# Differential attention, routed experts, selective state-space scan and a sign network

A Trainium2 kernel in Tile, and a series of changes to it. Each change is traced through the code, then its result is given.

The residual stream stays in SBUF as `acc`, and each sublayer adds its result there after a layer norm whose output is transposed into `xnT` or `xT`. In attention, `project_qk` writes queries and keys, split into a rounded part and a remainder, to DRAM scratch; `load` brings them back into a ring of `kcs` tiles and four `qsts` tiles, a first pass finds each query's maximum, and a second pass computes the exponentials and accumulates values in `av`. A list named `beside`, sorted by time, threads projections, loads and first-pass steps between the second-pass steps, and the tensor engine keeps the written order inside `tc.manual_schedule`. Semaphores between engines and slot releases are generated from the tiles' accesses. The experts, the scan with its DRAM-broadcast rows, and the sign network follow with pooled tiles and PSUM accumulation groups.

## The inputs

The reference program's inputs, by name, type and shape:

~~~text
L0_attn_x: float32 [2, 2048, 256]
L0_attn_w_attn: float32 [256, 768]
L0_attn_w_proj: float32 [256, 256]
L0_attn_lambda_q1: float32 [8]
L0_attn_lambda_q2: float32 [8]
L0_attn_lambda_k1: float32 [8]
L0_attn_lambda_k2: float32 [8]
L0_attn_gamma: float32 [16]
L0_ffn_gate_w: float32 [8, 256]
L0_ffn_beta: float32 [8]
L0_ffn_gate_proj_w: float32 [8, 256, 512]
L0_ffn_up_proj_w: float32 [8, 256, 512]
L0_ffn_down_proj_w: float32 [8, 512, 256]
L0_ffn_shared_gate_w: float32 [1, 256, 512]
L0_ffn_shared_up_w: float32 [1, 256, 512]
L0_ffn_shared_down_w: float32 [1, 512, 256]
L1_attn_in_proj_w: float32 [1024, 256]
L1_attn_conv_w: float32 [512, 1, 4]
L1_attn_conv_b: float32 [512]
L1_attn_x_proj_w: float32 [48, 512]
L1_attn_dt_proj_w: float32 [512, 16]
L1_attn_dt_proj_b: float32 [512]
L1_attn_A_log: float32 [512, 16]
L1_attn_D_skip: float32 [512]
L1_attn_out_proj_w: float32 [256, 512]
L1_ffn_k0: bool [512, 1024]
L1_ffn_k1: bool [1024, 1024]
L1_ffn_k2: bool [1024, 256]
L1_ffn_s0: float32 []
L1_ffn_s1: float32 []
L1_ffn_s2: float32 []
~~~

## The kernel

This version passes the check below.

~~~python
import math
from contextlib import ExitStack
import concourse.bass as bass
import concourse.tile as tile
from concourse import mybir
from concourse.masks import make_identity
from concourse._compat import with_exitstack
F32 = mybir.dt.float32
F32R = mybir.dt.float32r
BF16 = mybir.dt.bfloat16
U8 = mybir.dt.uint8
AF = mybir.ActivationFunctionType
ALU = mybir.AluOpType
AX = mybir.AxisListType
PSUM = bass.MemoryType.PSUM
DRAM = bass.MemoryType.DRAM
P = 128
EPS = 1e-5
LAMBDA_INIT = 0.8 - 0.6 * math.exp(-0.3 * (1 - 1))
MASKED = -(2.0**100)
def new(pool, shape, name, dtype=F32, **kw):
    return pool.tile(shape, dtype, name=name, tag=name, **kw)
def interleave(*sequences):
    order = []
    for k, steps in enumerate(sequences):
        n = len(steps)
        order += [((i + 0.5) / n, k, step) for i, step in enumerate(steps)]
    for _, _, step in sorted(order, key=lambda x: x[:2]):
        step()
@with_exitstack
def block_kernel(ctx: ExitStack, tc: tile.TileContext, t: dict, out: bass.AP):
    nc = tc.nc
    x = t["L0_attn_x"]
    B, S, C = x.shape
    NT = B * S
    NTILE = NT // P
    NBLK = NT // 512
    KC = C // P
    x_t = x.flatten_outer_dims().rearrange("(n p) c -> p n c", p=P)
    out_t = out.flatten_outer_dims().rearrange("(n p) c -> p n c", p=P)
    const = ctx.enter_context(tc.tile_pool(name="const", bufs=1))
    ident = new(const, [P, P], "ident")
    make_identity(nc, ident)
    eps = new(const, [P, 1], "eps")
    nc.gpsimd.memset(eps, EPS)
    accp = ctx.enter_context(tc.tile_pool(name="acc", bufs=1))
    acc = new(accp, [P, NTILE, C], "acc")
    for n in range(NBLK):
        eng = nc.sync if n % 2 == 0 else nc.scalar
        eng.dma_start(acc[:, 4 * n : 4 * n + 4, :], x_t[:, 4 * n : 4 * n + 4, :])
    stat = ctx.enter_context(tc.tile_pool(name="stat", bufs=1))
    mv = new(stat, [P, NTILE, 2], "mv")
    rstd = new(stat, [P, NTILE], "rstd")
    work = ctx.enter_context(tc.tile_pool(name="work", bufs=3))
    def layernorm_stats(n0, n1):
        for n in range(n0, n1):
            st = new(work, [P, nc.vector.BN_STATS_DIM], "bnst")
            nc.vector.bn_stats(st, acc[:, n, :])
            nc.vector.bn_aggr(mv[:, n, :], st)
        nc.scalar.activation(rstd[:, n0:n1], mv[:, n0:n1, 1], AF.Sqrt, bias=eps)
        nc.vector.reciprocal(rstd[:, n0:n1], rstd[:, n0:n1])
    def normalised_transpose(blk, dst, psum_pool, tag):
        xns = []
        for i in range(4):
            n = 4 * blk + i
            xn = new(work, [P, C], "xn", bufs=4)
            nc.vector.tensor_scalar(
                xn, acc[:, n, :], mv[:, n, 0:1], rstd[:, n : n + 1], ALU.subtract, ALU.mult
            )
            xns.append(xn)
        for k in range(KC):
            tp = new(psum_pool, [P, 512], tag)
            for i in range(4):
                nc.tensor.transpose(tp[:, i * P : (i + 1) * P], xns[i][:, k * P : (k + 1) * P], ident)
            if k % 2 == 0:
                nc.scalar.copy(dst[:, k, :], tp)
            else:
                nc.vector.tensor_copy(dst[:, k, :], tp)
    layer0 = ExitStack()
    xp = layer0.enter_context(tc.tile_pool(name="xnT", bufs=1))
    xnT = new(xp, [P, KC, NT], "xnT")
    with tc.tile_pool(name="ps_ln", bufs=4, space=PSUM) as ps:
        step = NTILE // 4
        for q in range(4):
            layernorm_stats(q * step, (q + 1) * step)
            for blk in range(q * step // 4, (q + 1) * step // 4):
                normalised_transpose(blk, xnT[:, :, blk * 512 : (blk + 1) * 512], ps, "tp")
    attention(tc, t, x, acc, xnT, ident, eps)
    w1p = ctx.enter_context(tc.tile_pool(name="w1", bufs=1, side="right"))
    w1 = load_layer1(tc, t, w1p)
    experts(tc, t, acc, xnT)
    layer0.close()
    step = NTILE // 4
    for q in range(4):
        layernorm_stats(q * step, (q + 1) * step)
    layer1(tc, t, B, S, acc, ident, w1, normalised_transpose, out_t)
def attention(tc, t, x, acc, xnT, ident, eps):
    nc = tc.nc
    B, S, C = x.shape
    KC = C // P
    NS = S // P
    NTB = S // 512
    HD = 8
    NG = C // (4 * HD)
    NH = NG * 2
    DV = 2 * HD
    NRING = 11
    R = 4 * HD
    with ExitStack() as ctx:
        wp = ctx.enter_context(tc.tile_pool(name="at_w", bufs=1))
        wqk = new(wp, [P, KC, 2 * C], "wqk")
        wv = new(wp, [P, KC, C], "wv")
        wo = new(wp, [P, KC, C], "wo")
        w_attn = t["L0_attn_w_attn"].rearrange("(k p) e -> p k e", p=P)
        nc.sync.dma_start(wqk, w_attn[:, :, : 2 * C])
        nc.scalar.dma_start(wv, w_attn[:, :, 2 * C :])
        nc.scalar.dma_start(wo, t["L0_attn_w_proj"].rearrange("(k p) e -> p k e", p=P))
        with tc.tile_pool(name="at_wl", bufs=1) as wl:
            gam = new(wl, [P, 1], "gam")
            nc.sync.dma_start(gam, t["gamma_rows"])
            for k in range(KC):
                nc.vector.tensor_scalar(
                    wo[:, k, :], wo[:, k, :], gam, 1.0 - LAMBDA_INIT, ALU.mult, ALU.mult
                )
            lv = new(wl, [P, 4, HD], "lv")
            for i, name in enumerate(("q1", "k1", "q2", "k2")):
                nc.sync.dma_start(lv[:, i, :], t[f"L0_attn_lambda_{name}"].partition_broadcast(P))
            lp = new(wl, [P, 2, HD], "lp")
            nc.vector.tensor_tensor(lp, lv[:, 0::2, :], lv[:, 1::2, :], ALU.mult)
            ls = new(wl, [P, 2], "ls")
            nc.vector.tensor_reduce(ls, lp, AX.X, ALU.add)
            nc.scalar.activation(ls, ls, AF.Exp)
            neglam = new(wp, [P, 1], "neglam")
            nc.vector.tensor_tensor(neglam, ls[:, 1:2], ls[:, 0:1], ALU.subtract)
            nc.vector.tensor_scalar(neglam, neglam, LAMBDA_INIT, None, ALU.subtract)
        identb = new(wp, [P, P], "identb", BF16)
        nc.vector.tensor_copy(identb, ident)
        mask_ts = new(wp, [P, P], "mask_ts", BF16)
        nc.gpsimd.memset(mask_ts, 0.0)
        nc.gpsimd.affine_select(
            out=mask_ts,
            in_=mask_ts,
            compare_op=ALU.is_ge,
            fill=MASKED,
            base=0,
            pattern=[[-1, P]],
            channel_multiplier=1,
        )
        halves = new(wp, [P, 2, 2, P], "halves", BF16)
        for i, m in enumerate((identb, mask_ts)):
            for half in range(2):
                for head in range(2):
                    nc.sync.dma_start(
                        halves[64 * head : 64 * head + 64, i, half, :],
                        m[64 * half : 64 * half + 64, :],
                    )
        kcs, qsts = [], []
        for i in range(NRING):
            kc = new(wp, [P, 2, 512], f"kc{i}", F32R)
            for r in (R, 64 + R):
                (nc.gpsimd if i % 2 else nc.vector).memset(kc[r : r + 2].bitcast(F32), 1.0)
            kcs.append(kc)
        for i in range(4):
            qst = new(wp, [P, 2, 512], f"qst{i}", F32R)
            for r in (R, 64 + R):
                nc.gpsimd.memset(qst[r : r + 1].bitcast(F32), 0.0)
            qsts.append(qst)
        dp = ctx.enter_context(tc.tile_pool(name="at_d", bufs=1, space=DRAM))
        sp = ctx.enter_context(tc.tile_pool(name="at_s", bufs=2))
        ps1 = ctx.enter_context(tc.tile_pool(name="at_ps1", bufs=2, space=PSUM))
        ps2 = ctx.enter_context(tc.tile_pool(name="at_ps2", bufs=3, space=PSUM))
        psa = ctx.enter_context(tc.tile_pool(name="at_psa", bufs=1, space=PSUM))
        av = new(psa, [P, 512], "av")
        nc.vector.memset(av, 0.0)
        scratch = {
            (n, b): new(dp, [2 * NH, *dims, S], f"{n}d{b}")
            for n, dims in (("q", (HD, 2)), ("k", (2, HD)))
            for b in range(B)
        }
        def project_qk(b, T):
            cols = slice(b * S + T * 512, b * S + (T + 1) * 512)
            heads = P // HD
            def one(n, e):
                scale = 1.0 / HD if n == "q" else 1.0
                off = C if n == "k" else 0
                pt = new(ps1, [P, 2, 512], "s1")[:, 0]
                for k in range(KC):
                    nc.tensor.matmul(
                        pt,
                        wqk[:, k, off + e * P : off + (e + 1) * P],
                        xnT[:, k, cols],
                        start=(k == 0),
                        stop=(k == KC - 1),
                    )
                parts = new(sp, [P, 2, 512], "parts", F32R)
                nc.scalar.activation(parts[:, 0], pt, AF.Copy, scale=scale)
                nc.vector.scalar_tensor_tensor(
                    parts[:, 1], pt, scale, parts[:, 0].bitcast(F32), ALU.mult, ALU.subtract
                )
                dst = scratch[n, b][e * heads : (e + 1) * heads, :, :, T * 512 : (T + 1) * 512]
                for part in range(2):
                    d = dst[:, :, part] if n == "q" else dst[:, part]
                    nc.sync.dma_start(d, parts[:, part].bitcast(F32))
            return [lambda n=n, e=e: one(n, e) for e in range(KC) for n in "kq"]
        vas = {}
        def project_v(b, T):
            def one(i):
                if i == 0:
                    vas[b, T] = new(sp, [P, 4, NH, DV + 1], "va", bufs=NTB + 1)
                    nc.gpsimd.memset(vas[b, T][:, :, :, DV : DV + 1], 1.0)
                n = b * NS + 4 * T + i
                pt = new(ps1, [P, 2, 512], "s1")[:, 0]
                for k in range(KC):
                    nc.tensor.matmul(
                        pt[:, :C],
                        xnT[:, k, n * P : (n + 1) * P],
                        wv[:, k, :],
                        start=(k == 0),
                        stop=(k == KC - 1),
                    )
                nc.scalar.copy(
                    vas[b, T][:, i, :, 0:DV], pt[:, :C].rearrange("p (h d) -> p h d", d=DV)
                )
            return [lambda i=i: one(i) for i in range(4)]
        def load(grp):
            b, T, g = grp["b"], grp["T"], grp["g"]
            for c in grp["k"] + [grp["q"]]:
                for u, last in users[id(c)]:
                    assert u["at"] >= grp["at"] or u.get("through", -1) >= last
            for j in range(4):
                pair, r = j // 2, 64 * (j % 2)
                kd, qd = scratch["k", b][4 * g + j], scratch["q", b][4 * g + j]
                qd = qd[..., T * 512 : (T + 1) * 512].rearrange("d c n -> (d c) n")
                nc.sync.dma_start(
                    grp["q"][r : r + R, pair].bitcast(F32),
                    qd[None].to_broadcast([2, 2 * HD, 512]),
                )
                kd = kd.rearrange("a d n -> (a d) n")[:, None]
                for ch in range(T + 1):
                    nc.sync.dma_start(
                        grp["k"][ch][r : r + R, pair].bitcast(F32),
                        kd[:, :, ch * 512 : (ch + 1) * 512].to_broadcast([2 * HD, 2, 512]),
                    )
            grp["mpart"] = new(sp, [P, 4, 4, NTB], "mpart")
        def first_pass(grp):
            T = grp["T"]
            pts = {}
            def scores(tt, ch, pair, i):
                last = ch == T
                width = (tt + 1) * P if last else 512
                if i:
                    pts[pair] = new(ps1, [P, 2, 512], "s1")
                pt = pts[pair]
                r = 64 * i
                nc.tensor.matmul(
                    pt[:, i, :width],
                    grp["q"][r : r + R + 1, pair, tt * P : (tt + 1) * P],
                    grp["k"][ch][r : r + R + 1, pair, :width],
                    start=True,
                    stop=not last,
                )
                if i:
                    return
                if last:
                    for half in range(2):
                        for head in range(2):
                            h = slice(64 * head, 64 * head + 64)
                            nc.tensor.matmul(
                                pt[:, head, tt * P : width],
                                halves[h, 0, half, :],
                                halves[h, 1, half, :],
                                start=False,
                                stop=half == 1,
                            )
                nc.vector.tensor_reduce(
                    grp["mpart"][:, tt, 2 * pair : 2 * pair + 2, ch : ch + 1],
                    pt[:, :, :width],
                    AX.X,
                    ALU.max,
                )
            def reduce():
                grp["mneg"] = new(sp, [P, 4, 4], "mneg")
                nc.vector.tensor_reduce(
                    grp["mneg"], grp["mpart"][:, :, :, : T + 1], AX.X, ALU.max, negate=True
                )
            def turn():
                pt = new(ps1, [P, 2, 512], "s1")[:, 0]
                for tt in range(4):
                    nc.tensor.matmul(
                        pt[0:4, tt * P : (tt + 1) * P],
                        grp["mneg"][:, tt, :],
                        ident,
                        start=True,
                        stop=True,
                    )
                mrow = new(sp, [4, 512], "mrow", F32R)
                nc.scalar.copy(mrow, pt[0:4])
                for j in range(4):
                    r = 64 * (j % 2) + R + 1
                    nc.sync.dma_start(
                        grp["q"][r : r + 1, j // 2].bitcast(F32), mrow[j : j + 1].bitcast(F32)
                    )
            steps = [
                lambda tt=tt, ch=ch, pair=pair, i=i: scores(tt, ch, pair, i)
                for ch in range(T + 1)
                for tt in range(4)
                for pair in range(2)
                for i in (1, 0)
            ]
            return steps, [reduce, turn]
        def second_pass(grp):
            b, T, g = grp["b"], grp["T"], grp["g"]
            nst = 4 * T + 4
            def score(st, j):
                lo = max(0, st - 4 * T) * P
                if (g, st, j) == (0, 0, 0):
                    grp["out"]["ao"] = new(sp, [P, 4, NH, DV], "ao")
                if j == 0:
                    grp[st] = new(sp, [P, 4, 512], "pr")
                pr = grp[st]
                r, pair = 64 * (j % 2), j // 2
                pt = new(ps2, [P, 512], "s2")
                nc.tensor.matmul(
                    pt[:, lo:],
                    grp["k"][st // 4][r : r + R + 2, pair, (st % 4) * P : (st % 4 + 1) * P],
                    grp["q"][r : r + R + 2, pair, lo:],
                    start=True,
                    stop=True,
                )
                nc.scalar.activation(pr[:, j, lo:], pt[:, lo:], AF.Exp)
                if st >= 4 * T:
                    block = pr[:, j, lo : lo + P]
                    nc.gpsimd.affine_select(
                        out=block,
                        in_=block,
                        compare_op=ALU.is_ge,
                        fill=0.0,
                        base=0,
                        pattern=[[1, P]],
                        channel_multiplier=-1,
                    )
            def values(st):
                lo = max(0, st - 4 * T) * P
                pr = grp.pop(st)
                grp["through"] = st
                for j in range(4):
                    nc.tensor.matmul(
                        av[32 * j : 32 * j + DV + 1, lo:],
                        vas[b, st // 4][:, st % 4, 2 * g + j // 2, :],
                        pr[:, j, lo:],
                        start=(st == 0),
                        stop=(st == nst - 1),
                    )
            def copy():
                grp["avs"] = new(sp, [P, 512], "avs", bufs=1)
                nc.scalar.copy(grp["avs"], av)
            def turn():
                pt = new(ps1, [P, 2, 512], "s1")[:, 0]
                for tt in range(4):
                    nc.tensor.transpose(
                        pt[:, tt * P : (tt + 1) * P], grp["avs"][:, tt * P : (tt + 1) * P], ident
                    )
                pt = pt.rearrange("p (t j d) -> p t j d", t=4, j=4)
                r = new(sp, [P, 4, 4, 1], "r")
                nc.vector.reciprocal(r, pt[:, :, :, DV : DV + 1])
                nc.vector.tensor_scalar(r[:, :, 1::2, :], r[:, :, 1::2, :], neglam, None, ALU.mult)
                n = new(sp, [P, 4, 4, DV], "n")
                nc.vector.tensor_tensor(
                    n, pt[:, :, :, 0:DV], r.to_broadcast([P, 4, 4, DV]), ALU.mult
                )
                nc.gpsimd.tensor_tensor(
                    grp["out"]["ao"][:, :, 2 * g : 2 * g + 2, :], n[:, :, 0::2, :], n[:, :, 1::2, :], ALU.add
                )
            return nst, score, values, copy, turn
        def project_out(b, T, out):
            def scale():
                ao = out["ao"]
                sq = new(sp, [P, 4 * NH, DV], "sq", bufs=1)
                a = ao.rearrange("p n h d -> p (n h) d")
                nc.gpsimd.tensor_tensor(sq, a, a, ALU.mult)
                ms = new(sp, [P, 4 * NH], "ms", bufs=1)
                nc.vector.tensor_reduce(ms, sq, AX.X, ALU.add)
                nc.scalar.activation(ms, ms, AF.Sqrt, bias=eps, scale=1.0 / DV)
                nc.vector.reciprocal(ms, ms)
                nc.gpsimd.tensor_tensor(
                    a, a, ms[:, :, None].to_broadcast([P, 4 * NH, DV]), ALU.mult
                )
            oTs = {}
            def turn(i):
                pt = new(ps1, [P, 2, 512], "s1")
                for k in range(KC):
                    nc.tensor.transpose(
                        pt[:, 0, k * P : (k + 1) * P],
                        out["ao"][:, i].rearrange("p h d -> p (h d)")[:, k * P : (k + 1) * P],
                        ident,
                    )
                oTs[i] = new(sp, [P, KC * P], "oT")
                nc.scalar.copy(oTs[i], pt[:, 0, : KC * P])
            def project(i):
                pt = new(ps1, [P, 2, 512], "s1")[:, 0]
                for k in range(KC):
                    nc.tensor.matmul(
                        pt[:, :C],
                        oTs[i][:, k * P : (k + 1) * P],
                        wo[:, k, :],
                        start=(k == 0),
                        stop=(k == KC - 1),
                    )
                n = b * NS + 4 * T + i
                nc.vector.tensor_tensor(acc[:, n, :], acc[:, n, :], pt[:, :C], ALU.add)
            steps = [scale]
            for i in range(4):
                steps += [lambda i=i: turn(i), lambda i=i: project(i)]
            return steps
        LEAD, FETCH = 3, 2
        groups, at = [], 0
        for b in range(B):
            for T in range(NTB):
                for g in range(NG):
                    groups.append(dict(b=b, T=T, g=g, at=at, n=4 * T + 4))
                    at += 4 * T + 4
        users = {}
        beside = []
        def place(begin, end, steps):
            for i, step in enumerate(steps):
                beside.append((begin + (end - begin) * i / len(steps), len(beside), step))
        ring = 0
        for i, grp in enumerate(groups):
            end = grp["at"] - LEAD
            begin = groups[i - 1]["at"] - LEAD if i else end - grp["n"]
            grp["q"] = qsts[i % 4]
            grp["k"] = [kcs[(ring + c) % NRING] for c in range(grp["T"] + 1)]
            ring += grp["T"] + 1
            for c, tile_ in enumerate(grp["k"]):
                users.setdefault(id(tile_), []).append((grp, 4 * c + 3))
            users.setdefault(id(grp["q"]), []).append((grp, grp["n"] - 1))
            place(begin - FETCH, begin - FETCH, [lambda grp=grp: load(grp)])
            steps, turned = first_pass(grp)
            place(begin, end, steps)
            place(end - 0.01, end + 0.5, turned)
            if grp["g"] == 0:
                b, T = grp["b"], grp["T"]
                grp["out"] = {}
                before = project_qk(b, T) + project_v(b, T)
                place(begin - FETCH - 2 - 2 * len(before), begin - FETCH - 2, before)
            else:
                grp["out"] = groups[i - 1]["out"]
            if grp["g"] == NG - 1:
                end = grp["at"] + grp["n"]
                place(end + 5, end + 14, project_out(grp["b"], grp["T"], grp["out"]))
        beside.sort(key=lambda x: x[:2])
        def until(time):
            while beside and beside[0][0] <= time:
                beside.pop(0)[2]()
        with tc.manual_schedule(engines={mybir.EngineType.PE}):
            tail = None
            for grp in groups:
                nst, score, values, copy, turn = second_pass(grp)
                for st in range(nst):
                    for j in range(4):
                        until(grp["at"] + st + j / 4 + 0.01)
                        score(st, j)
                        if j == 2:
                            if st:
                                values(st - 1)
                            elif tail is not None:
                                tail[0]()
                        if (st, j) == (1, 2) and tail is not None:
                            tail[1]()
                            tail = None
                def last(values=values, copy=copy, nst=nst):
                    values(nst - 1)
                    copy()
                tail = last, turn
            tail[0]()
            tail[1]()
            until(math.inf)
def experts(tc, t, acc, xnT):
    nc = tc.nc
    KC, NT = xnT.shape[1], xnT.shape[2]
    NTILE, NBLK = NT // P, NT // 512
    E, C, M = t["L0_ffn_gate_proj_w"].shape
    MC = M // P
    with ExitStack() as ctx:
        rp = ctx.enter_context(tc.tile_pool(name="ex_r", bufs=1))
        wp = ctx.enter_context(tc.tile_pool(name="ex_w", bufs=2))
        hp = ctx.enter_context(tc.tile_pool(name="ex_h", bufs=2))
        ps = ctx.enter_context(tc.tile_pool(name="ex_ps", bufs=2, space=PSUM))
        def load(e):
            if e < E:
                srcs = [t[f"L0_ffn_{n}_proj_w"][e] for n in ("gate", "up", "down")]
            else:
                srcs = [t[f"L0_ffn_shared_{n}_w"][0] for n in ("gate", "up", "down")]
            wg = new(wp, [P, KC, M], "wg")
            wu = new(wp, [P, KC, M], "wu")
            wd = new(wp, [P, MC, C], "wd")
            for w, src in zip((wg, wu, wd), srcs):
                nc.sync.dma_start(w, src.rearrange("(k p) m -> p k m", p=P))
            return wg, wu, wd
        gw = new(rp, [P, KC, E], "gw")
        nc.sync.dma_start(gw, t["gate_wT"].rearrange("(k p) e -> p k e", p=P))
        beta = new(rp, [P, E], "beta")
        nc.sync.dma_start(beta, t["L0_ffn_beta"].partition_broadcast(P))
        loaded = load(0)
        pl = new(ps, [P, NTILE, E], "g")
        for n in range(NTILE):
            for k in range(KC):
                nc.tensor.matmul(
                    pl[:, n, :],
                    xnT[:, k, n * P : (n + 1) * P],
                    gw[:, k, :],
                    start=(k == 0),
                    stop=(k == KC - 1),
                )
        lb = new(rp, [P, NTILE, E], "lb")
        nc.vector.tensor_tensor(lb, pl, beta[:, None, :].to_broadcast([P, NTILE, E]), ALU.add)
        cw = new(rp, [P, NTILE, E], "cw")
        nc.scalar.activation(cw, pl, AF.Sigmoid)
        rank = new(rp, [P, NTILE, E], "rank")
        nc.vector.memset(rank, 0.0)
        for e in range(E):
            before = new(rp, [P, NTILE, E], "before", bufs=2)
            nc.vector.tensor_tensor(
                before[:, :, : e + 1],
                lb[:, :, e : e + 1].to_broadcast([P, NTILE, e + 1]),
                lb[:, :, : e + 1],
                ALU.is_gt,
            )
            if e + 1 < E:
                nc.vector.tensor_tensor(
                    before[:, :, e + 1 :],
                    lb[:, :, e : e + 1].to_broadcast([P, NTILE, E - e - 1]),
                    lb[:, :, e + 1 :],
                    ALU.is_ge,
                )
            nc.vector.tensor_tensor(rank, rank, before, ALU.add)
        nc.vector.scalar_tensor_tensor(cw, rank, 2.0, cw, ALU.is_lt, ALU.mult)
        def up(blk, wg, wu):
            cols = slice(blk * 512, (blk + 1) * 512)
            hT = new(hp, [P, MC, 512], "hT")
            for m in range(MC):
                pg = new(ps, [P, 512], "g")
                pu = new(ps, [P, 512], "u")
                for pt, w in ((pg, wg), (pu, wu)):
                    for k in range(KC):
                        nc.tensor.matmul(
                            pt,
                            w[:, k, m * P : (m + 1) * P],
                            xnT[:, k, cols],
                            start=(k == 0),
                            stop=(k == KC - 1),
                        )
                sg = new(hp, [P, 512], "sg", bufs=3)
                nc.scalar.activation(sg, pg, AF.Silu)
                nc.vector.tensor_tensor(hT[:, m, :], sg, pu, ALU.mult)
            return hT
        def down(e, blk, hT, wd):
            for i in range(4):
                n = 4 * blk + i
                po = new(ps, [P, C], "o", bufs=3)
                for m in range(MC):
                    nc.tensor.matmul(
                        po,
                        hT[:, m, i * P : (i + 1) * P],
                        wd[:, m, :],
                        start=(m == 0),
                        stop=(m == MC - 1),
                    )
                if e < E:
                    nc.vector.scalar_tensor_tensor(
                        acc[:, n, :], po, cw[:, n, e : e + 1], acc[:, n, :], ALU.mult, ALU.add
                    )
                else:
                    nc.vector.tensor_tensor(acc[:, n, :], acc[:, n, :], po, ALU.add)
        behind = None
        for e in range(E + 1):
            wg, wu, wd = loaded
            for blk in range(NBLK):
                hT = up(blk, wg, wu)
                if behind is not None:
                    down(*behind)
                behind = (e, blk, hT, wd)
                if blk == 0 and e < E:
                    loaded = load(e + 1)
        down(*behind)
def load_layer1(tc, t, pool):
    nc = tc.nc
    DI, N = t["L1_attn_A_log"].shape
    C = t["in_projT"].shape[0]
    R = t["dt_projT"].shape[0]
    KC, DC = C // P, DI // P
    F = t["L1_ffn_k1"].shape[0]
    FC = F // P
    w = {}
    w["in"] = new(pool, [P, KC, 2 * DI], "w_in")
    nc.sync.dma_start(w["in"], t["in_projT"].rearrange("(k p) e -> p k e", p=P))
    w["xp"] = new(pool, [P, DC, R + 2 * N], "w_xp")
    nc.sync.dma_start(w["xp"], t["x_projT"].rearrange("(k p) e -> p k e", p=P))
    w["dt"] = new(pool, [R, DI], "w_dt")
    nc.sync.dma_start(w["dt"], t["dt_projT"])
    w["out"] = new(pool, [P, DC, C], "w_out")
    nc.sync.dma_start(w["out"], t["out_projT"].rearrange("(k p) e -> p k e", p=P))
    w["conv"] = new(pool, [P, DC, 4], "w_conv")
    nc.sync.dma_start(w["conv"], t["L1_attn_conv_w"].rearrange("(k p) o j -> p k (o j)", p=P))
    for name, src in (("conv_b", "conv_b"), ("dt_b", "dt_proj_b"), ("D", "D_skip")):
        w[name] = new(pool, [P, DC, 1], f"w_{name}")
        nc.sync.dma_start(w[name], t[f"L1_attn_{src}"].rearrange("(k p o) -> p k o", p=P, o=1))
    w["A"] = new(pool, [P, DC, N], "w_A")
    nc.sync.dma_start(w["A"], t["L1_attn_A_log"].rearrange("(k p) s -> p k s", p=P))
    nc.scalar.activation(w["A"], w["A"], AF.Exp)
    nc.vector.tensor_scalar(w["A"], w["A"], -1.0, None, ALU.mult)
    w["s"] = new(pool, [P, 3], "w_s")
    for i in range(3):
        nc.sync.dma_start(w["s"][:, i : i + 1], t[f"L1_ffn_s{i}"].partition_broadcast(P))
    nc.vector.tensor_scalar(w["s"][:, 0:2], w["s"][:, 0:2], 2.0, None, ALU.mult)
    w["f0"] = new(pool, [P, KC, F], "w_f0")
    w["f1"] = new(pool, [P, FC, F], "w_f1")
    w["f2"] = new(pool, [P, FC, C], "w_f2")
    with tc.tile_pool(name="bits", bufs=2) as bp:
        b0 = new(bp, [P, 2 * KC, F], "b0", U8, bufs=1)
        nc.scalar.dma_start(b0, t["L1_ffn_k0"].rearrange("(k p) f -> p k f", p=P))
        for k in range(KC):
            nc.vector.tensor_tensor(w["f0"][:, k, :], b0[:, k, :], b0[:, KC + k, :], ALU.subtract)
            nc.gpsimd.tensor_scalar(w["f0"][:, k, :], w["f0"][:, k, :], 2.0, 0.0, ALU.mult, ALU.add)
        for name, src in (("f1", "L1_ffn_k1"), ("f2", "L1_ffn_k2")):
            n = w[name].shape[2]
            bits = t[src].rearrange("(k p) f -> p k f", p=P)
            for h in range(0, FC, 4):
                b1 = new(bp, [P, 4, n], f"b{name}", U8)
                nc.scalar.dma_start(b1, bits[:, h : h + 4, :])
                nc.gpsimd.tensor_scalar(
                    w[name][:, h : h + 4, :], b1, 2.0, -1.0, ALU.mult, ALU.add
                )
    return w
def layer1(tc, t, B, S, acc, ident, w, normalised_transpose, out_t):
    nc = tc.nc
    DI, N = t["L1_attn_A_log"].shape
    R = t["dt_projT"].shape[0]
    C = acc.shape[2]
    KC, DC = C // P, DI // P
    F = w["f1"].shape[2]
    FC = F // P
    L = 512
    NSEG = S // L
    with ExitStack() as ctx:
        xp = ctx.enter_context(tc.tile_pool(name="l1_x", bufs=1))
        hp = ctx.enter_context(tc.tile_pool(name="l1_h", bufs=2))
        bp = ctx.enter_context(tc.tile_pool(name="l1_b", bufs=3))
        fp = ctx.enter_context(tc.tile_pool(name="l1_f", bufs=1))
        dp = ctx.enter_context(tc.tile_pool(name="l1_d", bufs=2, space=DRAM))
        psy = ctx.enter_context(tc.tile_pool(name="l1_psy", bufs=1, space=PSUM))
        psf = ctx.enter_context(tc.tile_pool(name="l1_psf", bufs=2, space=PSUM))
        psm = ctx.enter_context(tc.tile_pool(name="l1_psm", bufs=2, space=PSUM))
        def sign_network(seg, xT):
            steps = []
            for half in range(2):
                cols = slice(half * 256, half * 256 + 256)
                h = {}
                def layer(src, dst, wname, nk, m, s, cols=None):
                    if m == 0:
                        h[dst] = new(fp, [P, FC, 256], dst)
                    pt = new(psf, [P, 256], "f")
                    for k in range(nk):
                        rhs = src[:, k, cols] if src is not None else h["h1"][:, k, :]
                        nc.tensor.matmul(
                            pt,
                            w[wname][:, k, m * P : (m + 1) * P],
                            rhs,
                            start=(k == 0),
                            stop=(k == nk - 1),
                        )
                    nc.scalar.activation(h[dst][:, m, :], pt, AF.Relu, scale=w["s"][:, s : s + 1])
                def last(i, half=half):
                    pt = new(psf, [P, 256], "f")
                    for k in range(FC):
                        nc.tensor.matmul(
                            pt,
                            h["h2"][:, k, i * P : (i + 1) * P],
                            w["f2"][:, k, :],
                            start=(k == 0),
                            stop=(k == FC - 1),
                        )
                    n = 4 * seg + 2 * half + i
                    nc.vector.scalar_tensor_tensor(
                        acc[:, n, :], pt, w["s"][:, 2:3], acc[:, n, :], ALU.mult, ALU.add
                    )
                steps += [
                    lambda m=m, c=cols, f=layer: f(xT, "h1", "f0", KC, m, 0, c) for m in range(FC)
                ]
                steps += [lambda m=m, f=layer: f(None, "h2", "f1", FC, m, 1) for m in range(FC)]
                steps += [lambda i=i, f=last: f(i) for i in range(2)]
            return steps
        carry = state = None
        for seg in range(B * NSEG):
            first = seg % NSEG == 0
            xT = new(xp, [P, KC, L], "xT")
            normalised_transpose(seg, xT, psm, "m")
            xc = new(xp, [P, DC, L + 3], "xc")
            if first:
                nc.gpsimd.memset(xc[:, :, 0:3], 0.0)
            else:
                nc.gpsimd.tensor_copy(xc[:, :, 0:3], carry)
            xs = new(xp, [P, DC, L], "xs")
            zs = new(xp, [P, DC, L], "zs")
            for c in range(2 * DC):
                pt = new(psm, [P, L], "m")
                for k in range(KC):
                    nc.tensor.matmul(
                        pt, w["in"][:, k, c * P : (c + 1) * P], xT[:, k, :],
                        start=(k == 0), stop=(k == KC - 1),
                    )
                if c < DC:
                    nc.scalar.copy(xc[:, c, 3:], pt)
                    nc.vector.tensor_scalar(
                        xs[:, c, :], xc[:, c, 0:L], w["conv"][:, c, 0:1], None, ALU.mult
                    )
                    for j in range(1, 4):
                        nc.vector.scalar_tensor_tensor(
                            xs[:, c, :], xc[:, c, j : j + L], w["conv"][:, c, j : j + 1],
                            xs[:, c, :], ALU.mult, ALU.add,
                        )
                    nc.scalar.activation(xs[:, c, :], xs[:, c, :], AF.Silu, bias=w["conv_b"][:, c, :])
                else:
                    nc.scalar.activation(zs[:, c - DC, :], pt, AF.Silu)
            carry = new(bp, [P, DC, 3], "carry")
            nc.gpsimd.tensor_copy(carry, xc[:, :, L:])
            pt = new(psm, [P, L], "m")
            for c in range(DC):
                nc.tensor.matmul(
                    pt[: R + 2 * N, :], w["xp"][:, c, :], xs[:, c, :],
                    start=(c == 0), stop=(c == DC - 1),
                )
            xd = new(xp, [R + 2 * N, L], "xd")
            nc.vector.tensor_copy(xd, pt[: R + 2 * N, :])
            bc = new(dp, [2, N, L], "bc")
            nc.sync.dma_start(bc.rearrange("o s l -> (o s) l"), xd[R:, :])
            dt = new(xp, [P, DC, L], "dt")
            dtx = new(xp, [P, DC, L], "dtx")
            for c0 in range(0, DC, 2):
                e = new(hp, [P, 2, L], "a")
                e1 = new(hp, [P, 2, L], "u")
                lg = new(hp, [P, 2, L], "h")
                for i in range(2):
                    c = c0 + i
                    pt = new(psm, [P, L], "m")
                    nc.tensor.matmul(
                        pt, w["dt"][:, c * P : (c + 1) * P], xd[0:R, :], start=True, stop=True
                    )
                    nc.scalar.activation(e[:, i, :], pt, AF.Abs, bias=w["dt_b"][:, c, :])
                    nc.vector.tensor_scalar(
                        dt[:, c, :], pt, w["dt_b"][:, c, :], 0.0, ALU.add, ALU.max
                    )
                nc.scalar.activation(e, e, AF.Exp, scale=-1.0)
                nc.gpsimd.tensor_scalar(e1, e, 1.0, 1.0, ALU.mult, ALU.add)
                nc.scalar.activation(lg, e1, AF.Ln)
                nc.vector.scalar_tensor_tensor(e1, e1, 1.0, e, ALU.subtract, ALU.subtract)
                d = dt[:, c0 : c0 + 2, :]
                nc.gpsimd.tensor_tensor(d, d, lg, ALU.add)
                nc.gpsimd.tensor_tensor(d, d, e1, ALU.subtract)
                nc.gpsimd.tensor_tensor(dtx[:, c0 : c0 + 2, :], d, xs[:, c0 : c0 + 2, :], ALU.mult)
            old, state = state, new(bp, [P, DC, N], "state", bufs=2)
            py = new(psy, [P, DC, L], "y")
            pending = []
            fill = sign_network(seg, xT)
            filled, total = 0, N * DC // 2
            def accumulate(s, c0, hc):
                for i in range(2):
                    nc.tensor.matmul(
                        py[:, c0 + i, :], ident, hc[:, i, :], start=(s == 0), stop=(s == N - 1)
                    )
            for s in range(N):
                bcs = new(bp, [P, 2, L], "bcs")
                nc.sync.dma_start(bcs, bc[:, s, :].partition_broadcast(P))
                for c0 in range(0, DC, 2):
                    a = new(hp, [P, 2, L], "a")
                    u = new(hp, [P, 2, L], "u")
                    h = new(hp, [P, 2, L], "h")
                    nc.gpsimd.tensor_tensor(
                        u, dtx[:, c0 : c0 + 2, :], bcs[:, 0:1, :].to_broadcast([P, 2, L]), ALU.mult
                    )
                    for i in range(2):
                        c = c0 + i
                        nc.scalar.activation(
                            a[:, i, :], dt[:, c, :], AF.Exp, scale=w["A"][:, c, s : s + 1]
                        )
                        nc.vector.tensor_tensor_scan(
                            h[:, i, :], a[:, i, :], u[:, i, :],
                            0.0 if first else old[:, c, s : s + 1], ALU.mult, ALU.add,
                        )
                    nc.gpsimd.tensor_copy(state[:, c0 : c0 + 2, s : s + 1], h[:, :, L - 1 : L])
                    nc.vector.tensor_tensor(
                        u, h, bcs[:, 1:2, :].to_broadcast([P, 2, L]), ALU.mult
                    )
                    if pending:
                        accumulate(*pending.pop(0))
                    pending.append((s, c0, u))
                    done = s * DC // 2 + c0 // 2 + 1
                    while filled < len(fill) * done // total:
                        fill[filled]()
                        filled += 1
            accumulate(*pending.pop(0))
            y = new(xp, [P, DC, L], "dtx")
            for c in range(DC):
                nc.vector.scalar_tensor_tensor(
                    y[:, c, :], xs[:, c, :], w["D"][:, c, :], py[:, c, :], ALU.mult, ALU.add
                )
                nc.gpsimd.tensor_tensor(y[:, c, :], y[:, c, :], zs[:, c, :], ALU.mult)
            for i in range(4):
                n = 4 * seg + i
                pt = new(psm, [P, L], "m")
                for c in range(DC):
                    nc.tensor.matmul(
                        pt[:, :C], y[:, c, i * P : (i + 1) * P], w["out"][:, c, :],
                        start=(c == 0), stop=(c == DC - 1),
                    )
                nc.vector.tensor_tensor(acc[:, n, :], acc[:, n, :], pt[:, :C], ALU.add)
            nc.sync.dma_start(
                out_t[:, 4 * seg : 4 * seg + 4, :], acc[:, 4 * seg : 4 * seg + 4, :]
            )
_AS_IS = [
    "L0_attn_x", "L0_attn_w_attn", "L0_attn_w_proj", "L0_attn_lambda_q1", "L0_attn_lambda_q2",
    "L0_attn_lambda_k1", "L0_attn_lambda_k2", "L0_ffn_beta", "L0_ffn_gate_proj_w",
    "L0_ffn_up_proj_w", "L0_ffn_down_proj_w", "L0_ffn_shared_gate_w", "L0_ffn_shared_up_w",
    "L0_ffn_shared_down_w", "L1_attn_conv_w", "L1_attn_conv_b", "L1_attn_dt_proj_b",
    "L1_attn_A_log", "L1_attn_D_skip",
]
_TRANSPOSED = {
    "gate_wT": "L0_ffn_gate_w",
    "in_projT": "L1_attn_in_proj_w",
    "x_projT": "L1_attn_x_proj_w",
    "dt_projT": "L1_attn_dt_proj_w",
    "out_projT": "L1_attn_out_proj_w",
}
def kernel(**inputs):
    import numpy as np
    import concourse.bacc as bacc
    from concourse.bass_utils import run_bass_kernel_spmd
    given = {k: np.asarray(v) for k, v in inputs.items()}
    laid = {k: given[k] for k in _AS_IS}
    for k, src in _TRANSPOSED.items():
        laid[k] = given[src].T
    laid["gamma_rows"] = np.tile(given["L0_attn_gamma"], 8).reshape(128, 1)
    for i in range(3):
        laid[f"L1_ffn_k{i}"] = given[f"L1_ffn_k{i}"]
        laid[f"L1_ffn_s{i}"] = given[f"L1_ffn_s{i}"].reshape(1)
    nc = bacc.Bacc("TRN2", target_bir_lowering=False, num_devices=1)
    arrays, args = {}, {}
    for k, a in laid.items():
        a = np.ascontiguousarray(a)
        arrays[f"in_{k}"] = a
        args[k] = nc.dram_tensor(
            f"in_{k}", a.shape, mybir.dt.from_np(a.dtype), kind="ExternalInput"
        ).ap()
    shape = given["L0_attn_x"].shape
    out = nc.dram_tensor("out", shape, F32, kind="ExternalOutput").ap()
    with tile.TileContext(nc) as tc:
        block_kernel(tc, args, out)
    r = run_bass_kernel_spmd(nc, [arrays], core_ids=[0])
    return r.results[0]["out"]
~~~

## The check

Each version is built for the chip and then run in the instruction-level simulator with its race detector on. The run must end, and the outputs must be finite and agree with the reference within bounds. A version can fail by a data race (a PSUM bank conflict among them), a semaphore race, a deadlock, NaN or inf, wrong values, a read of memory that it has not written, or a refusal by the build. The simulator fills memory that was never written with NaN and refuses most reads of bytes that still belong to an earlier tile. Tile gives a tile its slot at its first write; tiles of one tag take their slots in the order in which the code first writes them, while other ready work may be reordered; a deadlock over slots is found when the kernel is built.

## Change 1, to the kernel above

~~~diff
--- before.py
+++ after.py
@@ -423,7 +423,7 @@
         beside = []
         def place(begin, end, steps):
             for i, step in enumerate(steps):
-                beside.append((begin + (end - begin) * i / len(steps), len(beside), step))
+                beside.append((begin + (end - begin) * (i + 0.5) / len(steps), len(beside), step))
         ring = 0
         for i, grp in enumerate(groups):
             end = grp["at"] - LEAD
~~~

The change moves every step that `place` schedules to the middle of its equal share of the interval instead of the start. Two things are to be checked: whether each `project_qk`, `load`, `scores`, `reduce` and `turn` step still comes before the steps that read its result, and whether the `s1` slot held from the `i=1` to the `i=0` step of `scores` leaves intervening steps a slot.

`until` runs the steps of `beside` in sorted order. The `project_qk` and `project_v` steps have shares of 2, so the last lands at `begin - FETCH - 3`. `load` is placed on an interval of zero length, so the added half changes nothing and it stays at `begin - FETCH`. The `scores` list has 16 * (T + 1) steps, and its last lands half a share before `end`. `reduce` moves to `end + 0.1175` and `turn` to `end + 0.3725`. As `end` is `grp["at"] - LEAD`, `turn` runs at `grp["at"] - 2.6275`, ahead of `score(0, 0)`. Every writer stays before its reader.

`ps1` has two `s1` slots, handed out from a free pool. `for i in (1, 0)` makes a tile's two steps neighbours in the list, and the next group's list begins at this group's `end`, so one `scores` tile is open at a time and one slot remains. A `turn`, `project_qk`, `project_v` or `project_out` step falling between holds its matmuls and its last reader, such as `nc.scalar.copy(mrow, pt[0:4])`, and none needs the `i=0` step. Each returns the slot to the next.

Verdict: it passes the check.

Result: the version passed the check.

## Change 2, to the kernel above

~~~diff
--- before.py
+++ after.py
@@ -158,13 +158,10 @@
         for i in range(NRING):
             kc = new(wp, [P, 2, 512], f"kc{i}", F32R)
             for r in (R, 64 + R):
-                (nc.gpsimd if i % 2 else nc.vector).memset(kc[r : r + 2].bitcast(F32), 1.0)
+                (nc.gpsimd if i % 2 else nc.vector).memset(kc[r : r + 1].bitcast(F32), 1.0)
             kcs.append(kc)
         for i in range(4):
-            qst = new(wp, [P, 2, 512], f"qst{i}", F32R)
-            for r in (R, 64 + R):
-                nc.gpsimd.memset(qst[r : r + 1].bitcast(F32), 0.0)
-            qsts.append(qst)
+            qsts.append(new(wp, [P, 2, 512], f"qst{i}", F32R))
         dp = ctx.enter_context(tc.tile_pool(name="at_d", bufs=1, space=DRAM))
         sp = ctx.enter_context(tc.tile_pool(name="at_s", bufs=2))
         ps1 = ctx.enter_context(tc.tile_pool(name="at_ps1", bufs=2, space=PSUM))
~~~

The change memsets one row per half of each `kc` tile instead of two, and removes the zero memsets of the `qst` tiles. Two things are to be checked: whether every row of `grp["q"]` in `r : r + R + 1` is written before `scores` reads it, and whether every row of `grp["k"]` in `r : r + R + 2` is written before `score` reads it.

`load` writes `grp["q"][r : r + R, pair]`; with `R = 4 * HD` equal to 32 these are rows 0–31 and 64–95. The first pass's `turn` writes the single row `r = 64 * (j % 2) + R + 1`, which is 33 or 97. `scores` reads `grp["q"][r : r + R + 1, pair, ...]`, rows 0–32 and 64–96. The first group uses `qsts[0]`, and its first step is `scores(0, 0, 0, 1)` with `r = 64`. Its stationary operand ends at row 96, which lies between the 95 of `load` and the 97 of `turn`, and held only what the removed memset put there. The matmul reads bytes that were never written.

The `kc` memset now covers `kc[r : r + 1]`, rows 32 and 96, while `score` reads `r : r + R + 2`, through rows 33 and 97. That is a second fault of the same kind. It is met later, because the group's `scores` steps end at `grp["at"] - LEAD`, three units before its `score`. On a chip, leftover bytes would enter the sums.

Verdict: it reads memory that it has not written, or goes out of bounds.

Result: the version read memory that it had not written, or went out of bounds.

~~~text
RuntimeError: Attempt to read data for sbuf tensor qst0_436 (id: 98) accessed memory that's partially uninitialized
~~~

## Change 3, to the kernel above

~~~diff
--- before.py
+++ after.py
@@ -262,15 +262,15 @@
                 if i:
                     return
                 if last:
-                    for half in range(2):
-                        for head in range(2):
-                            h = slice(64 * head, 64 * head + 64)
+                    for turn in range(2):
+                        for half in range(2):
+                            h = slice(64 * half, 64 * half + 64)
                             nc.tensor.matmul(
-                                pt[:, head, tt * P : width],
-                                halves[h, 0, half, :],
-                                halves[h, 1, half, :],
+                                pt[:, half ^ turn, tt * P : width],
+                                identb[h],
+                                mask_ts[h],
                                 start=False,
-                                stop=half == 1,
+                                stop=turn == 1,
                             )
                 nc.vector.tensor_reduce(
                     grp["mpart"][:, tt, 2 * pair : 2 * pair + 2, ch : ch + 1],
~~~

The change applies the first-pass mask from `identb` and `mask_ts` directly, each partition half serving both heads in alternating order, instead of from `halves`. Two things are to be checked: whether each head's `pt` bank receives both mask halves exactly once on top of its scores, and whether matmuls on different partition halves never write one `pt` bank at the same time.

`pt` is `[P, 2, 512]` in fp32, two banks of 2 KiB chosen by the middle index. The four mask matmuls run as (turn, half) = (0, 0), (0, 1), (1, 0), (1, 1), and `half ^ turn` sends them to banks 0, 1, 1, 0. Bank 0 gets halves 0 and 1, bank 1 gets halves 1 and 0, and `stop` falls on the last into each. Each head receives both mask halves once.

`identb[h]` and `mask_ts[h]` have 64 rows starting at partition 0 or 64, so `half` picks the row tile of the array. The second matmul uses the tile at 64 and writes bank 1; the third, next on the same engine, uses the tile at 0 and also writes bank 1, over all 128 partitions and 128 columns. The Trainium skill's TensorE page says matmuls in different row groups overlap, starting about 4 ns apart, so issue order does not separate the writes. Its PSUM page says two row tiles of one tiling mode writing one bank and quadrant collide. Already the first `scores` tile, with `ch == T == 0`, races on bank 1.

Verdict: it fails with a data race.

Result: the version failed with a data race.

~~~text
PsumBankConflict: PSUM bank conflict (core 0): PE WRITE(s1_529) and the earlier PE WRITE(s1_529) both use PSUM bank 3, partitions 0-31, and nothing orders them: the earlier instruction is PE instruction #86 and engine PE is only synchronized with PE instructions through #78. PSUM collision: two Tensor Engine matmuls from different row tiles (stationary operands at SBUF partitions 64 and 0, tiling mode 64x128) write the same PSUM bank quadrant (partitions 0-127 and 0-127) without ordering. The PE array runs different row tiles of one tiling mode concurrently; on trn2 this is NRT error 1004 (PSUM_COLLISION) at 4 or more fp32 columns per matmul and silently wrong sums at 1-2 columns. Order the two with a semaphore wait, or put them on different banks. (neuron-cc's scheduler fences such pairs, in a pass concourse does not run; Tile serializes the accesses to each PSUM bank.)
[cut]
~~~
